# A change to a kernel

A Trainium2 kernel in raw Bass. Each change is traced through the code before it is run; then its result is given, and at the end why.

## The inputs

From the reference program:

~~~python
kernel_name = 'mk_flamingo_gated_d1_seqx_r8_68a506'
~~~

The reference program's inputs, by name, type and shape:

~~~text
x: float32 [8, 128, 256]
ctx_2048: float32 [8, 128, 256]
mask_Bx1x2048_fk1: float32 [8, 1, 256]
g_xattn: float32 [1]
g_ffn: float32 [1]
L0_xattn_Wq: float32 [128, 128]
L0_xattn_bq: float32 [128]
L0_xattn_Wk: float32 [128, 128]
L0_xattn_bk: float32 [128]
L0_xattn_Wv: float32 [128, 128]
L0_xattn_bv: float32 [128]
L0_ffn_W1: float32 [1024, 256]
L0_ffn_W2: float32 [256, 1024]
~~~

## The kernel

This version passes the check below. Parts that the changes do not touch are left out, as marked.

~~~python
from contextlib import ExitStack
import concourse.bass as bass
from concourse import mybir
F32 = mybir.dt.float32
BF16 = mybir.dt.bfloat16
F16 = mybir.dt.float16
ALU = mybir.AluOpType
ACT = mybir.ActivationFunctionType
AX_X = mybir.AxisListType.X
HD = 8
NEG = 1000000.0
EPS = 1e-5
ROUND = 1536.0
def gated_block(nc, x, ctx_in, mask, g_xattn, g_ffn, Wq, bq, Wk, bk, Wv, bv, W1, W2, out):
    B, C, T = x.shape
    H = C // HD
    FF = W1.shape[0]
    PAIRS = B // 2
# ... lines 19 to 25 stand in the diff
    NEG_FIRST = NEG * HD ** 0.5
    FC = FF // 128
    DC = T // 128
    PROBS = 4
    VEC = 3
    WN = FF * T
    VH = 32
    V_LEN = 2 * DC * H * VH
    O_COLS = (HP + 1) * HD
    with ExitStack() as ctx:
        def sb(name, shape, dt):
            return ctx.enter_context(nc.sbuf_tensor(name, shape, dt))
# ... lines 38 to 41 left out
        ps_exp = psum("ps_exp", [128, 2, 1024], F32)
        ps_max = psum("ps_max", [128, VEC, 512], F32)
        ps_pv = psum("ps_pv", [128, 512], F32)
        x_sb = sb("x_sb", [128, B, T], F32)
        c_sb = sb("c_sb", [128, PAIRS, 2 * T], F32)
        xn = sb("xn", [128, 2 * T], F32)
        mask_b = sb("mask_b", [128, B, T], F32)
        mask_t = sb("mask_t", [128, B, DC], F32)
        mask_s = sb("mask_s", [128, B, DC], F32)
# ... lines 51 to 59 stand in the diff
        row_by = sb("row_by", [128, 2], F32)
        k_mask0 = sb("k_mask0", [128, T], F32)
        bv_b = sb("bv_b", [128, 128], F32)
        gates = sb("gates", [128, 2], F32)
        tg = sb("tg", [128, 2], F32)
        ident = sb("ident", [128, 128], F32)
# ... lines 66 to 76 stand in the diff
        pv_sb = sb("pv_sb", [128, 2, T], F32)
        stats = sb("stats", [128, 2, 6], F32)
        mv = sb("mv", [128, 2, 2], F32)
        rstd = sb("rstd", [128, 2], F32)
        minus_half = sb("minus_half", [128, 2], F32)
        minus_one = sb("minus_one", [128, 1], F32)
        nmx = sb("nmx", [128, 4, DC, HP], F32)
        negm = sb("negm", [HP, T], F32)
# ... lines 85 to 93 left out
        w_nat = [sb(f"w{w + 1}_nat", [128, WN // 128], F32) for w in range(2)]
# ... lines 95 to 98 left out
        y = sb("y", [128, T], F32)
        yq = sb("yq", [128, T], F16)
# ... lines 101 to 111 stand in the diff
            ln2_stats y_ready y_max y_scale yq_ready tanh_done up_out h_max h_scale hq_ready stored
            w_sum w_scaled w_rounded w_quant w_copied dve pool""".split()
        S = {n: sem(n) for n in names}
# ... lines 115 to 134 stand in the diff
            return g % 2 == 1 and g < AHEAD
        MIX = ("q", "k", "shift", "y_turn", "h_turn")
# ... lines 137 to 148 left out
        exp_at = {u: n for n, u in enumerate(exp_order)}
        mix_order = [u for u in exp_order if u[0] in MIX]
        mix_at = {u: n for n, u in enumerate(mix_order)}
        FIRST_ORDER = [("k", 0), ("q", 0), ("k", 1), ("q", 1), ("k", 2), ("q", 2), ("k", 3), ("q", 3)]
        def first_bank(what, u):
            if u < 2:
                return {("k", 0): ps_pv[:], ("q", 0): ps_max[:, 2, :], ("k", 1): ps_exp[:, 1, 512:1024],
# ... lines 156 to 216 stand in the diff
            sp.wait_ge(S["stored"], 16 * B)
        @block.gpsimd
        def _(pool):
            n = [0]
            def link(ins):
                n[0] += 1
                ins.then_inc(S["pool"], 1)
                pool.wait_ge(S["pool"], n[0])
            def identity(eye):
# ... lines 226 to 254 stand in the diff
                nc.gpsimd.tensor_tensor(rows[:, 0, u, 0:T], rows[:, 0, u, 0:T], m, ALU.mult).then_inc(S["first_mask"], 1)
# ... lines 256 to 270 stand in the diff
                link(nc.gpsimd.affine_select(out=v, in_=v, compare_op=ALU.not_equal, fill=1.0, base=0,
                                             pattern=[[-16, 2], [-32, 4], [-1, HD]], channel_multiplier=1))
# ... lines 273 to 283 stand in the diff
                v = v_aug[:, p % 2, 16:16 + V_LEN].rearrange("s (i n) -> s i n", i=2 * DC)
                v = v.rearrange("s i (h d) -> s i h d", h=H)
                m = mask_s[:, 2 * p:2 * p + 2, :].rearrange("s b c -> s (b c)").unsqueeze(2).unsqueeze(3)
# ... lines 287 to 293 stand in the diff
                                                  rstd[:, i:i + 1], ALU.subtract, ALU.mult)
# ... lines 295 to 302 stand in the diff
                                        ALU.mult).then_inc(S["qk_ready"], 1)
            def normalise_y(b):
                pool.wait_ge(S["ln2_stats"], b + 1)
                link(inverse_std(mv2[:, 1:2], rstd2[:], minus_half[:, 0:1]))
                nc.gpsimd.tensor_scalar(y[:], x_sb[:, b, :], mv2[:, 0:1], rstd2[:], ALU.subtract, ALU.mult).then_inc(S["y_ready"], 1)
# ... lines 308 to 310 left out
            def quantise_y(b):
                at = [ys[:, b, i:i + 1] for i in range(4)]
                pool.wait_ge(S["y_max"], b + 1)
                quant_scale(at, 1e-5, 1.0 / 127.0)
                if b >= 1:
                    pool.wait_ge(S["exp_full"], exp_at[("y_turn", b - 1)] + 1)
# ... lines 317 to 326 stand in the diff
                    pool.wait_ge(S["exp_full"], exp_at[("h_turn", b - 1)] + 1)
                nc.gpsimd.tensor_scalar(hq[:], hb[:], at[3], ROUND, ALU.mult, ALU.add).then_inc(S["hq_ready"], 1)
# ... lines 329 to 338 stand in the diff
                        pair_normalise(i)
                    if what in ("k", "q"):
# ... lines 341 to 346 left out
                        quantise_y(i)
                    if what == "h_quant":
# ... lines 349 to 383 stand in the diff
                if p:
# ... lines 385 to 391 stand in the diff
                    act.wait_ge(S["w_sum"], i)
                nc.scalar.activation(hb[:], w_nat[i // 2][:, i % 2 * FF:(i % 2 + 1) * FF], ACT.Abs,
# ... lines 394 to 399 left out
            def copy_weights(w):
                n = exp_at[("w_turn", w)]
                act.wait_ge(S["exp_full"], n + 1)
                for half in range(2):
# ... lines 404 to 407 left out
                    else:
                        dst = w2T[:, 4 * half:4 * half + 4, :]
                        src = src.rearrange("f (c d) -> f c d", c=4)
                    nc.scalar.activation(dst, src, ACT.Copy, bias=-ROUND).then_inc(S["w_copied"], 1)
            for s in range(-AHEAD, LAST):
                if 0 <= s < SLOTS:
                    act.wait_ge(S["exp_full"], exp_at[("exp", s)] + 1)
                    if s >= PROBS:
# ... lines 416 to 423 stand in the diff
                    nc.scalar.activation(pv_sb[:, q // 2 % 2, :], ps_pv[:, 0:T], ACT.Copy).then_inc(S["pv_copied"], 1)
                for what, i in events(s):
                    if what in ("first2", "first3"):
                        evac_first("k", int(what[-1]))
# ... lines 428 to 434 stand in the diff
                        round_weights(i)
                    if what == "w_turn":
# ... lines 437 to 439 left out
                    if what in ("shift", "y_turn", "upa", "upb", "h_turn"):
                        n = exp_at[(what, i)]
                        bank = ps_exp[:, n % 2, :]
                        act.wait_ge(S["exp_full"], n + 1)
                    if what == "shift":
# ... lines 445 to 450 stand in the diff
                        nc.scalar.activation(yT[:], bank[:, 0:T // 2].bitcast(F16), ACT.Copy,
                                             bias=-ROUND).then_inc(S["mix_out"], 1)
# ... lines 453 to 458 left out
                    if what == "h_turn":
                        if i >= 1:
                            act.wait_ge(S["vec_full"], vec_at[("down", i - 1)] + 1)
                        nc.scalar.activation(hT[:], bank[:, 0:512].bitcast(F16), ACT.Copy, bias=-ROUND).then_inc(S["mix_out"], 1)
        @block.vector
        def _(dve):
            n = [0]
            def link(ins):
# ... lines 467 to 514 stand in the diff
                    dve.wait_ge(S["ld_bv"], 16)
                if p < 2:
                    dve.wait_ge(S["v_clear"], p + 1)
                else:
                    dve.wait_ge(S["pv_done"], QUADS // PAIRS * (p - 1))
                out_v = v_aug[:, p % 2, 16:16 + V_LEN].rearrange("s (i h d) -> s i h d", i=2 * DC, h=H)[:, :, :, 0:HD]
# ... lines 521 to 544 stand in the diff
                if g % 4 == 0 and n >= 4:
                    dve.wait_ge(S["exp_full"], exp_at[("shift", n - 4)] + 1)
# ... lines 547 to 591 left out
            def y_max(b):
                dve.wait_ge(S["y_ready"], b + 1)
                nc.vector.tensor_reduce(ys[:, b, 0:1], y[:], AX_X, ALU.max, apply_absolute_value=True).then_inc(S["y_max"], 1)
            def silu(b, half):
                at = exp_at[(("upa", "upb")[half], b)]
                here = slice(512 * half, 512 * half + 512)
# ... lines 598 to 606 stand in the diff
                dve.wait_ge(S["vec_full"], at + 1)
                nc.vector.scalar_tensor_tensor(out=x_sb[:, b, :], in0=ps_max[:, at % VEC, 0:T], scalar=hs[:, b, 4:5],
                                               in1=x_sb[:, b, :], op0=ALU.mult, op1=ALU.add).then_inc(S["vec_out"], 1)
            for s in range(-AHEAD, LAST):
# ... lines 611 to 618 left out
                for what, i in events(s):
# ... lines 620 to 635 left out
                    if what == "y_max":
                        y_max(i)
                    if what == "ha":
# ... lines 639 to 645 stand in the diff
        def _(pe):
            def turn_projection(what, loaded):
                pe.wait_ge(S[loaded], 16)
                nc.tensor.transpose(turn_bank[what][:, 0:128], wqkv[:, "qkv".index(what), :], ident[:]).then_inc(S["wT_ready"], 1)
            def project(what, p, bank):
                o = "qkv".index(what)
# ... lines 652 to 659 stand in the diff
                    if p:
                        pe.wait_ge(S["xn_ready"], p)
# ... lines 662 to 664 left out
                for j in range(2 * DC):
                    ins = nc.tensor.matmul(bank[:, j * 128:(j + 1) * 128], c_sb[:, p, j * 128:(j + 1) * 128],
                                           wT[:, 2, :], start=True, stop=True)
                return ins
            def project_first(what, u):
                o = "qk".index(what)
# ... lines 671 to 696 stand in the diff
                pe.wait_ge(S["ld_mflat"], 16)
                nc.tensor.transpose(turn_bank["m"][:, 0:B * DC], mflat[:], ident[0:16, 0:16]).then_inc(S["wT_ready"], 1)
            def take_vec(u):
# ... lines 700 to 705 stand in the diff
            def take_exp(u):
                n = exp_at[u]
                if n == 0:
                    pe.wait_ge(S["weights_T"], 2)
                elif n == 1:
                    pe.wait_ge(S["first_set"], 4)
                else:
                    what, i = exp_order[n - 2]
                    if what == "exp":
# ... lines 715 to 763 left out
            def attend(q, c):
                b, half = q // 4, q % 2
                if c == 0:
                    pe.wait_ge(S["exp_done"], 2 * q + 2)
                    pe.wait_ge(S["v_ready"], b // 2 + 1)
                    if half == 0 and q:
                        pe.wait_ge(S["pv_copied"], q // 2)
                for j in range(4):
                    h = 4 * (q % 4) + j
                    g = 2 * q + j // 2
                    o = (j % 2) * 512 + c * T
                    v0 = 16 + ((b % 2 * DC + c) * H + h) * VH - 16 * half
                    ins = nc.tensor.matmul(ps_pv[32 * j:32 * j + 32, 0:T], v_aug[:, b // 2 % 2, v0:v0 + 32],
                                           probs[:, g % PROBS, o:o + T], start=(half == 0 and c == 0), stop=(half == 1 and c == 1))
                if c == 1:
                    ins.then_inc(S["pv_done"], 1)
# ... lines 780 to 833 left out
            for s in range(-AHEAD, LAST):
# ... lines 835 to 843 left out
                for c in range(DC):
# ... lines 845 to 849 left out
                    if to_max:
                        for hh in range(2):
                            ins = max_scores(to_max[hh], g, hh, c)
                            if c == DC - 1:
                                ins.then_inc(S["vec_full"], 1)
                    if to_beside is not None:
                        for hh in range(2):
# ... lines 857 to 864 stand in the diff
                    if what == "first2":
                        pe.wait_ge(S["first_set"], 2)
                        project_first("k", 2)
                        project_first("q", 2)
                    if what == "first3":
                        pe.wait_ge(S["first_bias"], 2)
# ... lines 871 to 910 left out
~~~

## The check

Each version is built for the chip and then run in the instruction-level simulator with its race detector on. The run must end, and the outputs must be finite and agree with the reference within bounds. A version can fail by a data race, a semaphore race, a deadlock, NaN or inf, wrong values, a read of memory that it has not written, or a refusal by the build. The simulator fills memory that was never written with NaN and refuses most reads of bytes that still belong to an earlier tile. The race detector takes semaphore waits and drains, with what follows from them, as order. Queue order serves between TensorE's matmuls and transposes, except in the row-tile case below; on another engine it does not order a compute instruction's write after an earlier compute instruction's read, whatever the distance. It also counts as data races, when nothing orders them, two engines on one PSUM bank and 32-partition quadrant, reads included; two matmuls from different row tiles of one tiling mode into one bank and quadrant; and two Pool instructions in which different Q7 cores both read or both write the same 16 partitions, the cores being counted from each operand's start partition. A wait on an engine's compute instruction covers its earlier compute instructions. Most reads of SBUF or PSUM bytes last written under another tensor's name are refused, padding included.

## Change 1, to the kernel above

~~~diff
--- before.py
+++ after.py
@@ -19,7 +19,7 @@
     HP = H // 2
     SLOTS = B * HP
     QUADS = SLOTS // 2
-    AHEAD = 9
+    AHEAD = 7
     QH = H // 4
     MASK_ROW = HD
     SHIFT_ROW = HD + 1
@@ -51,9 +51,8 @@
         wqkv = sb("wqkv", [128, 3, 128], F32)
         wT = sb("wT", [128, 3, 128], F32)
         wT4 = sb("wT4", [128, 2, QH, 128], F32)
-        brow = sb("brow", [1, 2, QH, 128], F32)
-        brow_std = sb("brow_std", [1, 2, 128], F32)
-        unit = sb("unit", [1, 2], F32)
+        brow = sb("brow", [2 * QH, 128], F32)
+        brow_std = sb("brow_std", [2, 128], F32)
         biases = sb("biases", [128, 2 * QH + 2], F32)
         row_mask = sb("row_mask", [128, 1], F32)
         row_shift = sb("row_shift", [128, 1], F32)
@@ -66,11 +65,12 @@
         ident16 = sb("ident16", [128, 128], F16)
         ones = sb("ones", [128, 128], F32)
         sel = sb("sel", [128, O_COLS], F32)
-        q4 = sb("q4", [128, PAIRS, QH, 2 * T], F32)
-        k4 = sb("k4", [128, PAIRS, QH, 2 * T], F32)
+        q4 = sb("q4", [128, 2, QH, 2 * T], F32)
+        k4 = sb("k4", [128, 2, QH, 2 * T], F32)
         qk = sb("qk", [128, 2, 2 * T], F32)
         mrow = sb("mrow", [4, B * T], F32)
         one_t = sb("one_t", [4, 2 * T], F32)
+        zero_t = sb("zero_t", [4, 2 * T], F32)
         mflat = sb("mflat", [16, 128], F32)
         v_aug = sb("v_aug", [128, 2, V_LEN + VH], F32)
         probs = sb("probs", [128, PROBS, 1024], F32)
@@ -101,11 +101,11 @@
         yT = sb("yT", [128, T], BF16)
         ys = sb("ys", [128, B, 4], F32)
         hb = sb("hb", [128, FF], F32)
-        hs = sb("hs", [128, B, 5], F32)
+        hs = sb("hs", [128, B, 6], F32)
         hq = sb("hq", [128, FF], F16)
         hT = sb("hT", [128, FF], BF16)
-        names = """ld_x0 ld_x1 ld_x_rest ld_mask0 ld_mask_rest ld_mrow ld_mflat ld_wq ld_wk ld_wv ld_bias ld_bv ld_gates ld_w1 ld_w2
-            consts rows_clear rows_set mrow_ready wT_ready weights_T std_T v_T bias_std bias_full bias_ready mask_ready tg_ready
+        names = """ld_x0 ld_xe ld_x1 ld_x_rest ld_mask0 ld_mask1 ld_mask_rest ld_ce ld_mrow ld_mflat ld_wq ld_wk ld_wv ld_bias ld_bias_std ld_bv ld_gates ld_w1 ld_w2
+            consts rows_clear rows_set k_mask mrow_ready wT_ready weights_T std_T v_T bias_full bias_ready bias_std mask_ready tg_ready
             ln_stats rstd_ready xn_first xn_ready first_ready first_set first_bias first_mask qk_ready v_ready v_clear
             vec_full vec_out amax_out mix_out exp_full exp_done
             shift_in pv_done pv_copied
@@ -115,20 +115,21 @@
         ld_c = [sem(f"ctx_in{p}") for p in range(PAIRS)]
         qk_rows = [sem(f"qk_rows_in{p}") for p in range(PAIRS)]
         fixed_rows = [sem(f"fixed_rows_in{p}") for p in range(PAIRS)]
-        PAIR_EVENTS = {"clear": -16, "stats": -14, "xn": -12, "k": -10, "q": -9, "rows": -8}
-        FIRST_EVENTS = {"first2": -9, "k": -8, "first3": -7, "q": -7, "rows": -7, "turn_v": -6, "copy_v": -5, "v": -4}
-        V_AT = 8
-        HALF_EVENTS = {"shift": 5 - AHEAD}
-        ENTRY_EVENTS = {"att": 10, "back": 12, "y_max": 15, "y_quant": 15, "y_turn": 17, "upa": 18, "upb": 19, "ha": 19,
-                        "hb": 20, "h_quant": 20, "h_turn": 23, "down": 24}
-        W_EVENTS = {"w_sum0": 1, "w_sum1": 2, "w_sum2": 3, "w_sum3": 4, "w_total": 5, "w_round0": 6, "w_round1": 7,
-                    "w_clip0": 8, "w_round2": 8, "w_round3": 9, "w_turn0": 9, "w_clip1": 10, "w_turn1": 11}
-        LAST = HP * (B - 1) + 25
+        PAIR_EVENTS = {"fixed": -10, "stats": -10, "xn": -9, "k": -8, "rows_k": -7, "q": -6, "rows_q": -5}
+        FIRST_EVENTS = {"first2": -7, "k": -6, "q": -6, "first3": -5, "rows_k": -5, "rows_q": -5, "turn_v": -4, "copy_v": -4,
+                        "mrow": -4, "load_w": -4, "v": -3, "clear": -2}
+        V_AT = 3
+        HALF_EVENTS = {"shift": 4 - AHEAD}
+        ENTRY_EVENTS = {"att": 9, "back": 11, "y_max": 13, "y_quant": 13, "y_turn": 15, "upa": 16, "ha": 16, "ra": 17,
+                        "upb": 18, "hb": 18, "rb": 19, "h_quant": 19, "h_turn": 21, "down": 23}
+        W_EVENTS = {"w_sum0": 4, "w_sum1": 5, "w_sum2": 6, "w_sum3": 7, "w_total": 8, "w_round0": 9, "w_round1": 10,
+                    "w_clip0": 11, "w_round2": 11, "w_round3": 12, "w_turn0": 13, "w_clip1": 13, "w_turn1": 15}
+        LAST = HP * (B - 1) + 24
         def events(s):
-            use = [(w, 0) for w, at in FIRST_EVENTS.items() if s == at]
+            use = [(w, n) for n in range(2 * B) for w, at in HALF_EVENTS.items() if s == HP // 2 * n + at]
+            use += [(w, 0) for w, at in FIRST_EVENTS.items() if s == at]
             use += [(w, p) for p in range(1, PAIRS) for w, at in PAIR_EVENTS.items() if s == 16 * p - AHEAD + at]
             use += [("v", p) for p in range(1, PAIRS) if s == 16 * p - V_AT]
-            use += [(w, n) for n in range(2 * B) for w, at in HALF_EVENTS.items() if s == HP // 2 * n + at]
             use += [(w[:-1], int(w[-1])) if w[-1] in "0123" else (w, 0) for w, at in W_EVENTS.items() if s == at]
             return use + [(w, b) for b in range(B) for w, at in ENTRY_EVENTS.items() if s == HP * b + at]
         def beside(g):
@@ -156,61 +157,73 @@
                         ("q", 1): ps_exp[:, 1, 0:512]}[what, u][:, 0:T]
             return ps_pv[:, 0:T] if what == "k" else ps_pv[:, T:2 * T]
         turn_bank = {"k": ps_exp[:, 0, 0:512], "q": ps_exp[:, 0, 512:1024], "v": ps_pv[:], "m": ps_pv[:, 128:256]}
-        bias_bank = ps_exp[:, 1, 0:512]
+        bias_bank, std_bank = ps_max[:, 0, 0:2 * QH], ps_max[:, 1, 0:2]
         block = ctx.enter_context(nc.Block())
         def at_rows(rows, b, h):
-            return rows[32 * (h % 4):32 * (h % 4) + 32, b // 2, h // 4, (b % 2) * T:(b % 2 + 1) * T]
+            return rows[32 * (h % 4):32 * (h % 4) + 32, b // 2 % 2, h // 4, (b % 2) * T:(b % 2 + 1) * T]
         def columns(p):
             return slice(0 if p else T, 2 * T)
         @block.sync
         def _(sp):
-            sp.dma_start(mflat[:], mask.rearrange("b o (c s) -> (b o c) s", s=128)).then_inc(S["ld_mflat"], 16)
-            sp.dma_start(x_sb[:, 0:2, :], x[0:2].rearrange("b c t -> c b t")).then_inc(S["ld_x0"], 16)
-            sp.dma_start(wqkv[:, 1, :], Wk).then_inc(S["ld_wk"], 16)
-            sp.dma_start(wqkv[:, 0, :], Wq).then_inc(S["ld_wq"], 16)
+            def load_x(b0, b1, done):
+                sp.dma_start(x_sb[:, b0:b1, :], x[b0:b1].rearrange("b c t -> c b t")).then_inc(done, 16)
             def load_mask(b0, b1, done):
                 sp.dma_start(mask_b[:, b0:b1, :].rearrange("p b t -> p (b t)"),
                              mask[b0:b1].rearrange("b o t -> o (b t)").to_broadcast([128, (b1 - b0) * T])).then_inc(done, 16)
-            load_mask(0, 2, S["ld_mask0"])
-            sp.dma_start(mrow[:], mask.rearrange("b o t -> o (b t)").to_broadcast([4, B * T])).then_inc(S["ld_mrow"], 16)
-            sp.dma_start(wqkv[:, 2, :], Wv).then_inc(S["ld_wv"], 16)
-            sp.dma_start(x_sb[:, 2:4, :], x[2:4].rearrange("b c t -> c b t")).then_inc(S["ld_x1"], 16)
-            load_mask(2, B, S["ld_mask_rest"])
-            sp.dma_start(x_sb[:, 4:B, :], x[4:B].rearrange("b c t -> c b t")).then_inc(S["ld_x_rest"], 16)
-            for p in range(2, PAIRS):
+            def load_ctx(p):
                 sp.dma_start(c_sb[:, p, :].rearrange("c (b t) -> c b t", b=2),
                              ctx_in[2 * p:2 * p + 2].rearrange("b c t -> c b t")).then_inc(ld_c[p], 16)
             def fixed(p):
-                sp.wait_ge(S["rows_clear"], p + 1)
-                sp.wait_ge(S["mrow_ready"], 1)
+                if p < 2:
+                    sp.wait_ge(S["rows_clear"], p + 1)
+                else:
+                    sp.wait_ge(S["exp_full"], exp_at[("exp", 2 * HP * (p - 1) - 1)] + 1)
+                sp.wait_ge(S["mrow_ready"], 1 + (p > 0))
                 at, b0 = columns(p), 2 * p + 1 - (p > 0)
                 every = [4, QH, (2 * p + 2 - b0) * T]
                 of = mask[b0:2 * p + 2].rearrange("b o t -> o (b t)").unsqueeze(1)
-                sp.dma_start(q4[MASK_ROW::32, p, :, at], of.to_broadcast(every)).then_inc(fixed_rows[p], 16)
-                sp.dma_start(k4[MASK_ROW::32, p, :, at],
+                sp.dma_start(q4[MASK_ROW::32, p % 2, :, at], of.to_broadcast(every)).then_inc(fixed_rows[p], 16)
+                sp.dma_start(k4[MASK_ROW::32, p % 2, :, at],
                              mrow[:, b0 * T:(2 * p + 2) * T].unsqueeze(1).to_broadcast(every)).then_inc(fixed_rows[p], 16)
-                sp.dma_start(k4[SHIFT_ROW::32, p, :, at], one_t[:, at].unsqueeze(1).to_broadcast(every)).then_inc(fixed_rows[p], 16)
-            def qk_to_rows(p):
-                sp.wait_ge(S["rows_clear"], p + 1)
-                at = columns(p)
-                for o, rows in ((1, k4), (0, q4)):
-                    sp.wait_ge(S["qk_ready"], 2 * p + 2 - o)
-                    for j in range(4):
-                        sp.dma_start(rows[32 * j:32 * j + HD, p, :, at], qk[32 * j:32 * j + 32, o, at]).then_inc(qk_rows[p], 16)
-            def shift_rows(n):
-                sp.wait_ge(S["mix_out"], mix_at[("shift", n)] + 1)
-                b, u = n // 2, n % 2 * 2
-                dst = q4[SHIFT_ROW::32, b // 2, u:u + 2, (b % 2) * T:(b % 2 + 1) * T]
-                sp.dma_start(dst, negm[:]).then_inc(S["shift_in"], 16)
+                rows, of = (k4, one_t) if p < 2 else (q4, zero_t)
+                sp.dma_start(rows[SHIFT_ROW::32, p % 2, :, at], of[:, at].unsqueeze(1).to_broadcast(every)).then_inc(fixed_rows[p], 16)
+            def qk_to_rows(what, p):
+                at, o = columns(p), "qk".index(what)
+                rows = (q4, k4)[o]
+                sp.wait_ge(S["qk_ready"], 2 * p + 2 - o)
+                for j in range(4):
+                    sp.dma_start(rows[32 * j:32 * j + HD, p % 2, :, at], qk[32 * j:32 * j + 32, o, at]).then_inc(qk_rows[p], 16)
+            load_x(0, 1, S["ld_x0"])
+            sp.dma_start(wqkv[:, 1, :], Wk).then_inc(S["ld_wk"], 16)
+            load_mask(0, 1, S["ld_mask0"])
+            load_x(1, 2, S["ld_xe"])
+            sp.dma_start(mrow[:], mask.rearrange("b o t -> o (b t)").to_broadcast([4, B * T])).then_inc(S["ld_mrow"], 16)
+            load_mask(1, 2, S["ld_mask1"])
+            sp.dma_start(mflat[:], mask.rearrange("b o (c s) -> (b o c) s", s=128)).then_inc(S["ld_mflat"], 16)
+            sp.dma_start(wqkv[:, 2, :], Wv).then_inc(S["ld_wv"], 16)
+            for o, g in ((0, g_xattn), (1, g_ffn)):
+                sp.dma_start(gates[:, o:o + 1], g.rearrange("(o c) -> o c", o=1).to_broadcast([128, 1])).then_inc(S["ld_gates"], 16)
+            sp.dma_start(bv_b[:], bv.rearrange("(o c) -> o c", o=1).to_broadcast([128, 128])).then_inc(S["ld_bv"], 16)
             fixed(0)
+            load_x(2, 4, S["ld_x1"])
+            load_ctx(1)
+            load_mask(2, B, S["ld_mask_rest"])
+            load_x(4, B, S["ld_x_rest"])
+            for p in range(2, PAIRS):
+                load_ctx(p)
             for s in range(-AHEAD, SLOTS):
                 for what, n in events(s):
-                    if what == "clear":
+                    if what == "fixed":
                         fixed(n)
-                    if what == "rows":
-                        qk_to_rows(n)
-                    if what == "shift":
-                        shift_rows(n)
+                    if what == "rows_k":
+                        qk_to_rows("k", n)
+                    if what == "rows_q":
+                        qk_to_rows("q", n)
+                    if what == "load_w":
+                        sp.dma_start(w_nat[0].rearrange("p (c d) -> p c d", c=FC),
+                                     W1.rearrange("(c p) d -> p c d", p=128)).then_inc(S["ld_w1"], 16)
+                        sp.dma_start(w_nat[1].rearrange("p (a f) -> p a f", a=DC),
+                                     W2.rearrange("(a p) f -> p a f", p=128)).then_inc(S["ld_w2"], 16)
             for b in range(B):
                 sp.wait_ge(S["vec_out"], vec_at[("down", b)] + 1)
                 sp.dma_start(out[b], x_sb[:, b, :]).then_inc(S["stored"], 16)
@@ -226,29 +239,28 @@
                 link(nc.gpsimd.memset(eye[:], 0.0))
                 nc.gpsimd.affine_select(out=eye[:], in_=eye[:], compare_op=ALU.not_equal, fill=1.0, base=0,
                                         pattern=[[-1, 128]], channel_multiplier=1).then_inc(S["consts"], 1)
+            nc.gpsimd.memset(brow_std[:], 0.0)
+            link(nc.gpsimd.memset(brow[:], 0.0))
+            nc.gpsimd.memset(brow[:, MASK_ROW::32], 1.0)
+            nc.gpsimd.memset(brow[0:QH, SHIFT_ROW::32], 1.0).then_inc(S["consts"], 1)
             identity(ident)
-            link(nc.gpsimd.memset(brow[:], 0.0))
-            nc.gpsimd.memset(brow[:, :, :, MASK_ROW::32], 1.0)
-            nc.gpsimd.memset(brow[:, 1, :, SHIFT_ROW::32], 1.0)
-            nc.gpsimd.memset(unit[:, 0:1], HD ** -0.5)
-            nc.gpsimd.memset(unit[:, 1:2], 1.0).then_inc(S["consts"], 1)
             nc.gpsimd.memset(wT4[:], 0.0).then_inc(S["consts"], 1)
             nc.gpsimd.memset(minus_half[:], -0.5)
             nc.gpsimd.memset(one_t[:], 1.0)
+            nc.gpsimd.memset(zero_t[:], 0.0)
             def inverse_std(var, r, minus):
                 link(nc.gpsimd.tensor_scalar(r, var, EPS, None, ALU.add))
                 return nc.gpsimd.tensor_tensor(r, r, minus, ALU.pow)
+            def entry_std(i):
+                pool.wait_ge(S["ln_stats"], i + 1)
+                inverse_std(mv[:, i, 1:2], rstd[:, i:i + 1], minus_half[:, 0:1]).then_inc(S["rstd_ready"], 1)
             def pair_std(p):
-                pool.wait_ge(S["ln_stats"], p + 1)
+                pool.wait_ge(S["ln_stats"], p + 2)
                 if p == 1:
                     pool.wait_ge(S["xn_first"], 2)
                 if p >= 2:
                     pool.wait_ge(S["xn_ready"], p - 1)
                 inverse_std(mv[:, :, 1], rstd[:], minus_half[:]).then_inc(S["rstd_ready"], 1)
-            pair_std(0)
-            identity(ident16)
-            nc.gpsimd.memset(ones[:], 1.0).then_inc(S["consts"], 1)
-            nc.gpsimd.memset(minus_one[:], -1.0).then_inc(S["consts"], 1)
             def mask_first(what, u):
                 pool.wait_ge(S["first_bias"], FIRST_ORDER.index((what, u)) - 3)
                 rows, m = (q4, mask_b[:, 0, :]) if what == "q" else (k4, k_mask0[:])
@@ -256,15 +268,6 @@
             def clear_rows(p):
                 nc.gpsimd.memset(k4[:, p, :, columns(p)], 0.0)
                 nc.gpsimd.memset(q4[:, p, :, columns(p)], 0.0).then_inc(S["rows_clear"], 1)
-            clear_rows(0)
-            pool.wait_ge(S["rows_set"], 1)
-            for what, u in FIRST_ORDER[4:6]:
-                mask_first(what, u)
-            def rest_of_prologue():
-                for what, u in FIRST_ORDER[6:]:
-                    mask_first(what, u)
-                set_sel()
-                clear_v()
             def set_sel():
                 link(nc.gpsimd.memset(sel[:], 0.0))
                 v = sel[:, 0:HP * HD].rearrange("p (i j d) -> p i j d", i=2, j=4)
@@ -273,11 +276,18 @@
                 v = sel[:, HP * HD:O_COLS].rearrange("p (i j) -> p i j", i=2)
                 nc.gpsimd.affine_select(out=v, in_=v, compare_op=ALU.not_equal, fill=1.0, base=-HD,
                                         pattern=[[-16, 2], [-32, 4]], channel_multiplier=1).then_inc(S["consts"], 1)
-            def clear_v():
-                for i in range(2):
-                    link(nc.gpsimd.memset(v_aug[:, i], 0.0))
-                    ins = nc.gpsimd.memset(v_aug[:, i, 16:16 + V_LEN].rearrange("s (n d) -> s n d", d=VH)[:, :, HD:HD + 1], 1.0)
-                    ins.then_inc(S["v_clear"], 1)
+            def clear_v(i):
+                link(nc.gpsimd.memset(v_aug[:, i], 0.0))
+                ins = nc.gpsimd.memset(v_aug[:, i, 16:16 + V_LEN].rearrange("s (n d) -> s n d", d=VH)[:, :, HD:HD + 1], 1.0)
+                ins.then_inc(S["v_clear"], 1)
+            clear_rows(0)
+            for i in range(2):
+                entry_std(i)
+            pool.wait_ge(S["xn_first"], 2)
+            identity(ident16)
+            nc.gpsimd.memset(ones[:], 1.0).then_inc(S["consts"], 1)
+            nc.gpsimd.memset(minus_one[:], -1.0).then_inc(S["consts"], 1)
+            clear_v(0)
             def mask_v(p):
                 pool.wait_ge(S["mask_ready"], 1)
                 pool.wait_ge(S["vec_out"], vec_at[("v", p)] + 1)
@@ -287,7 +297,7 @@
                 v = v[:, :, :, 0:HD]
                 nc.gpsimd.tensor_tensor(v, v, m.to_broadcast([128, 2 * DC, H, HD]), ALU.mult).then_inc(S["v_ready"], 1)
             def pair_normalise(p):
-                pool.wait_ge(S["rstd_ready"], p + 1)
+                pool.wait_ge(S["rstd_ready"], p + 2)
                 pool.wait_ge(S["exp_full"], exp_at[("q", p - 1)] + 1)
                 for i in range(2):
                     ins = nc.gpsimd.tensor_scalar(xn[:, i * T:(i + 1) * T], x_sb[:, 2 * p + i, :], mv[:, i, 0:1],
@@ -295,8 +305,8 @@
                 ins.then_inc(S["xn_ready"], 1)
             def mask_qk(what, p):
                 o = "qk".index(what)
-                if p == 1:
-                    pool.wait_ge(S["ld_mask_rest"], 16)
+                if p < 2:
+                    pool.wait_ge(S["ld_mask_rest"] if p else S["ld_mask1"], 16)
                 pool.wait_ge(S["mix_out"], mix_at[(what, p)] + 1)
                 at, b0 = columns(p), 2 * p + 1 - (p > 0)
                 nc.gpsimd.tensor_tensor(qk[:, o, at], qk[:, o, at], mask_b[:, b0:2 * p + 2, :].rearrange("p b t -> p (b t)"),
@@ -317,10 +327,11 @@
                 nc.gpsimd.tensor_scalar(yq[:], y[:], at[2], ROUND, ALU.mult, ALU.add).then_inc(S["yq_ready"], 1)
                 nc.gpsimd.tensor_scalar(at[3], at[1], half_mean[:], None, ALU.mult).then_inc(S["y_scale"], 1)
             def quantise_h(b):
-                at = [hs[:, b, i:i + 1] for i in range(5)]
+                at = [hs[:, b, i:i + 1] for i in range(6)]
                 step = ys[:, b, 3:4]
-                pool.wait_ge(S["h_max"], b + 1)
-                link(nc.gpsimd.tensor_scalar(at[1], at[0], step, 1e-5, ALU.mult, ALU.max))
+                pool.wait_ge(S["h_max"], 2 * b + 2)
+                link(nc.gpsimd.tensor_scalar(at[1], at[0], at[5], step, ALU.max, ALU.mult))
+                link(nc.gpsimd.tensor_scalar(at[1], at[1], 1e-5, None, ALU.max))
                 link(nc.gpsimd.tensor_tensor(at[2], at[1], minus_one[:], ALU.pow))
                 link(nc.gpsimd.tensor_scalar(at[3], at[2], step, 127.0, ALU.mult, ALU.mult))
                 if b >= 1:
@@ -329,10 +340,13 @@
                 nc.gpsimd.tensor_scalar(at[4], at[1], gate_mean[:], None, ALU.mult).then_inc(S["h_scale"], 1)
             for s in range(-AHEAD, LAST):
                 for what, i in events(s):
-                    if what == "first3":
-                        rest_of_prologue()
+                    if what in ("first2", "first3"):
+                        mask_first("k", int(what[-1]))
+                        mask_first("q", int(what[-1]))
                     if what == "clear":
-                        clear_rows(i)
+                        clear_rows(1)
+                        clear_v(1)
+                        set_sel()
                     if what == "stats":
                         pair_std(i)
                     if what == "xn":
@@ -349,35 +363,54 @@
                         quantise_h(i)
         @block.scalar
         def _(act):
-            def load_ctx(p):
-                act.dma_start(c_sb[:, p, :].rearrange("c (b t) -> c b t", b=2),
-                              ctx_in[2 * p:2 * p + 2].rearrange("b c t -> c b t")).then_inc(ld_c[p], 16)
-            load_ctx(0)
+            def load_entry(b, done):
+                act.dma_start(c_sb[:, b // 2, b % 2 * T:(b % 2 + 1) * T], ctx_in[b]).then_inc(done, 16)
+            load_entry(0, ld_c[0])
+            act.dma_start(wqkv[:, 0, :], Wq).then_inc(S["ld_wq"], 16)
+            act.wait_ge(S["consts"], 1)
+            for o, bvec in ((1, bk), (0, bq)):
+                act.dma_start(brow[QH * (1 - o):QH * (2 - o), :].rearrange("u (j r) -> u j r", j=4)[:, :, 0:HD],
+                              bvec.rearrange("(u j d) -> u j d", u=QH, d=HD)).then_inc(S["ld_bias"], 16)
             act.wait_ge(S["consts"], 2)
+            nc.scalar.activation(tg[:], ident[:, 0:2], ACT.Tanh).then_inc(S["tg_ready"], 1)
             for o, bvec in ((1, bk), (0, bq)):
-                act.dma_start(brow[:, o, :, :].rearrange("p u (j r) -> p (u j) r", j=4)[:, :, 0:HD],
-                              bvec.rearrange("(o n d) -> o n d", o=1, d=HD)).then_inc(S["ld_bias"], 16)
-            act.dma_start(bv_b[:], bv.rearrange("(o c) -> o c", o=1).to_broadcast([128, 128])).then_inc(S["ld_bv"], 16)
-            for o, g in ((0, g_xattn), (1, g_ffn)):
-                act.dma_start(gates[:, o:o + 1], g.rearrange("(o c) -> o c", o=1).to_broadcast([128, 1])).then_inc(S["ld_gates"], 16)
-            load_ctx(1)
-            act.dma_start(w_nat[0].rearrange("p (c d) -> p c d", c=FC),
-                          W1.rearrange("(c p) d -> p c d", p=128)).then_inc(S["ld_w1"], 16)
-            act.dma_start(w_nat[1].rearrange("p (a f) -> p a f", a=DC),
-                          W2.rearrange("(a p) f -> p a f", p=128)).then_inc(S["ld_w2"], 16)
-            act.wait_ge(S["ld_bias"], 32)
-            for o in range(2):
-                nc.scalar.activation(brow_std[:, o, :].rearrange("p (j d u) -> p u j d", j=4, u=QH),
-                                     brow[:, o, :, :].rearrange("p u (j r) -> p u j r", j=4)[:, :, :, 0:HD],
-                                     ACT.Copy).then_inc(S["bias_std"], 1)
+                act.dma_start(brow_std[1 - o:2 - o, :].rearrange("o (jd u) -> o jd u", u=QH),
+                              bvec.rearrange("(o u jd) -> o jd u", o=1, u=QH)).then_inc(S["ld_bias_std"], 16)
+            load_entry(1, S["ld_ce"])
+            def turn_q():
+                act.wait_ge(S["consts"], 3)
+                act.wait_ge(S["wT_ready"], 2)
+                src = turn_bank["q"][:, 0:128].rearrange("c (u j d) -> c u j d", u=QH, j=4)
+                dst = wT4[:, 0, :, :].rearrange("c u (j r) -> c u j r", j=4)[:, :, :, 0:HD]
+                nc.scalar.activation(dst, src, ACT.Copy, scale=HD ** -0.5).then_inc(S["weights_T"], 1)
+            def std_weights():
+                act.wait_ge(S["weights_T"], 2)
+                for o in (1, 0):
+                    src = wT4[:, o, :, :].rearrange("c u (j r) -> c u j r", j=4)[:, :, :, 0:HD]
+                    dst = wT[:, o, :].rearrange("c (j d u) -> c u j d", j=4, u=QH)
+                    nc.scalar.activation(dst, src, ACT.Copy).then_inc(S["std_T"], 1)
+            def std_biases():
+                act.wait_ge(S["bias_full"], 2)
+                for o in (1, 0):
+                    ins = nc.scalar.activation(biases[:, 2 * QH + 1 - o:2 * QH + 2 - o], std_bank[:, 1 - o:2 - o], ACT.Copy,
+                                               scale=1.0 if o else HD ** -0.5)
+                ins.then_inc(S["bias_std"], 1)
+            turn_q()
+            act.wait_ge(S["ld_mask0"], 16)
+            act.wait_ge(S["rows_set"], 1)
+            nc.scalar.activation(k_mask0[:], mask_b[:, 0, :], ACT.Identity, bias=row_by[:, 1:2],
+                                 scale=row_by[:, 0:1]).then_inc(S["k_mask"], 1)
             act.wait_ge(S["ld_mrow"], 16)
-            nc.scalar.activation(mrow[:], mrow[:], ACT.Copy, bias=-NEG, scale=NEG).then_inc(S["mrow_ready"], 1)
+            nc.scalar.activation(mrow[:, T:2 * T], mrow[:, T:2 * T], ACT.Copy, bias=-NEG, scale=NEG).then_inc(S["mrow_ready"], 1)
+            std_weights()
+            std_biases()
             def evac_first(what, u):
                 o = "qk".index(what)
                 act.wait_ge(S["first_ready"], 2 * u + 2)
                 nc.scalar.activation((k4 if o else q4)[:, 0, u, 0:T], first_bank(what, u), ACT.Identity,
-                                     bias=biases[:, QH * o + u:QH * o + u + 1]).then_inc(S["first_bias"], 1)
+                                     bias=biases[:, QH * (1 - o) + u:QH * (1 - o) + u + 1]).then_inc(S["first_bias"], 1)
             act.wait_ge(S["bias_ready"], 1)
+            act.wait_ge(S["bias_std"], 1)
             def add_bias(what, p):
                 o, n = "qk".index(what), exp_at[(what, p)]
                 act.wait_ge(S["exp_full"], n + 1)
@@ -385,7 +418,7 @@
                     act.wait_ge(qk_rows[p - 1], 16 * 8)
                 at = columns(p)
                 nc.scalar.activation(qk[:, o, at], ps_exp[:, n % 2, at], ACT.Identity,
-                                     bias=biases[:, 2 * QH + o:2 * QH + o + 1]).then_inc(S["mix_out"], 1)
+                                     bias=biases[:, 2 * QH + 1 - o:2 * QH + 2 - o]).then_inc(S["mix_out"], 1)
             def sum_weights(i):
                 act.wait_ge(S["ld_w2"] if i >= 2 else S["ld_w1"], 16)
                 if i:
@@ -416,8 +449,8 @@
                         act.wait_ge(S["pv_done"], (s - PROBS) // 2 + 1)
                     nc.scalar.activation(probs[:, s % PROBS, :], ps_exp[:, exp_at[("exp", s)] % 2, :],
                                          ACT.Exp).then_inc(S["exp_done"], 1)
-                if s >= 5 and s % 4 == 1 and s < SLOTS + 2:
-                    q = (s - 3) // 2
+                if s >= 4 and s % 4 == 0 and s <= SLOTS:
+                    q = (s - 2) // 2
                     act.wait_ge(S["pv_done"], q + 1)
                     if q // 4:
                         act.wait_ge(S["vec_full"], vec_at[("att", q // 4 - 1)] + 1)
@@ -428,7 +461,11 @@
                         evac_first("q", int(what[-1]))
                     if what == "turn_v":
                         act.wait_ge(S["ld_gates"], 32)
+                        act.wait_ge(S["tg_ready"], 1)
                         nc.scalar.activation(tg[:], gates[:], ACT.Tanh).then_inc(S["tg_ready"], 1)
+                    if what == "mrow":
+                        nc.scalar.activation(mrow[:, 2 * T:], mrow[:, 2 * T:], ACT.Copy, bias=-NEG,
+                                             scale=NEG).then_inc(S["mrow_ready"], 1)
                     if what == "w_sum":
                         sum_weights(i)
                     if what == "w_round":
@@ -445,6 +482,10 @@
                         if i >= 1:
                             act.wait_ge(S["shift_in"], 16 * i)
                         nc.scalar.activation(negm[:], bank[0:HP, 0:T], ACT.Copy).then_inc(S["mix_out"], 1)
+                        act.wait_ge(S["mix_out"], mix_at[("shift", i)] + 1)
+                        b, u = i // 2, i % 2 * 2
+                        act.dma_start(q4[SHIFT_ROW::32, b // 2 % 2, u:u + 2, (b % 2) * T:(b % 2 + 1) * T],
+                                      negm[:]).then_inc(S["shift_in"], 16)
                     if what == "y_turn":
                         if i >= 1:
                             act.wait_ge(S["exp_full"], exp_at[("upb", i - 1)] + 1)
@@ -467,48 +508,42 @@
                 n[0] += 1
                 ins.then_inc(S["dve"], 1)
                 dve.wait_ge(S["dve"], n[0])
+            def entry_stats(i):
+                dve.wait_ge(S["ld_xe"] if i else S["ld_x0"], 16)
+                link(nc.vector.bn_stats(stats[:, i, :], x_sb[:, i, :]))
+                nc.vector.bn_aggr(mv[:, i, :], stats[:, i, :]).then_inc(S["ln_stats"], 1)
             def pair_stats(p):
-                dve.wait_ge(S["ld_x_rest"] if p >= 2 else S["ld_x1"] if p else S["ld_x0"], 16)
+                dve.wait_ge(S["ld_x_rest"] if p >= 2 else S["ld_x1"], 16)
                 if p >= 2:
                     dve.wait_ge(S["xn_ready"], p - 1)
                 for i in range(2):
                     link(nc.vector.bn_stats(stats[:, i, :], x_sb[:, 2 * p + i, :]))
                 nc.vector.bn_aggr(mv[:, 0, :], stats[:, 0, :])
                 nc.vector.bn_aggr(mv[:, 1, :], stats[:, 1, :]).then_inc(S["ln_stats"], 1)
-            dve.wait_ge(S["consts"], 1)
+            dve.wait_ge(S["consts"], 2)
             nc.vector.tensor_reduce(row_mask[:], ident[:, MASK_ROW::32], AX_X, ALU.add)
             link(nc.vector.tensor_reduce(row_shift[:], ident[:, SHIFT_ROW::32], AX_X, ALU.add))
             link(nc.vector.tensor_scalar(row_by[:, 0:1], row_mask[:], NEG_FIRST - 1.0, 1.0, ALU.mult, ALU.add))
             nc.vector.tensor_tensor(row_by[:, 0:1], row_by[:, 0:1], row_shift[:], ALU.subtract)
             nc.vector.scalar_tensor_tensor(out=row_by[:, 1:2], in0=row_mask[:], scalar=-NEG_FIRST, in1=row_shift[:],
-                                           op0=ALU.mult, op1=ALU.add)
-            pair_stats(0)
-            def turn_projection(o):
-                dve.wait_ge(S["wT_ready"], (2, 1, 4)[o])
-                src = turn_bank["qkv"[o]][:, 0:128]
-                if o < 2:
-                    by = HD ** -0.5 if o == 0 else 1.0
-                    src = src.rearrange("c (u j d) -> c u j d", u=QH, j=4)
-                    dst = wT4[:, o, :, :].rearrange("c u (j r) -> c u j r", j=4)[:, :, :, 0:HD]
-                    nc.vector.tensor_scalar(dst, src, by, None, ALU.mult).then_inc(S["weights_T"], 1)
-                else:
-                    nc.vector.tensor_copy(wT[:, 2, :], src).then_inc(S["v_T"], 1)
-            def std_weights():
-                for o in (1, 0):
-                    src = wT4[:, o, :, :].rearrange("c u (j r) -> c u j r", j=4)[:, :, :, 0:HD]
-                    dst = wT[:, o, :].rearrange("c (j d u) -> c u j d", j=4, u=QH)
-                    nc.vector.tensor_copy(dst, src).then_inc(S["std_T"], 1)
-            def normalise_first():
-                dve.wait_ge(S["rstd_ready"], 1)
-                for i in range(2):
-                    nc.vector.tensor_scalar(xn[:, i * T:(i + 1) * T], x_sb[:, i, :], mv[:, i, 0:1],
-                                            rstd[:, i:i + 1], ALU.subtract, ALU.mult).then_inc(S["xn_first"], 1)
+                                           op0=ALU.mult, op1=ALU.add).then_inc(S["rows_set"], 1)
+            entry_stats(0)
+            def turn_k():
+                dve.wait_ge(S["consts"], 3)
+                dve.wait_ge(S["wT_ready"], 1)
+                src = turn_bank["k"][:, 0:128].rearrange("c (u j d) -> c u j d", u=QH, j=4)
+                dst = wT4[:, 1, :, :].rearrange("c u (j r) -> c u j r", j=4)[:, :, :, 0:HD]
+                nc.vector.tensor_copy(dst, src).then_inc(S["weights_T"], 1)
+            def normalise_first(i):
+                dve.wait_ge(S["rstd_ready"], i + 1)
+                nc.vector.tensor_scalar(xn[:, i * T:(i + 1) * T], x_sb[:, i, :], mv[:, i, 0:1],
+                                        rstd[:, i:i + 1], ALU.subtract, ALU.mult).then_inc(S["xn_first"], 1)
             def set_first(what, u):
                 o = "qk".index(what)
                 dve.wait_ge(S["first_ready"], FIRST_ORDER.index((what, u)) + 1)
                 rows, m = (k4, k_mask0[:]) if o else (q4, mask_b[:, 0, :])
                 nc.vector.scalar_tensor_tensor(out=rows[:, 0, u, 0:T], in0=first_bank(what, u),
-                                               scalar=biases[:, QH * o + u:QH * o + u + 1],
+                                               scalar=biases[:, QH * (1 - o) + u:QH * (1 - o) + u + 1],
                                                in1=m, op0=ALU.add, op1=ALU.mult).then_inc(S["first_set"], 1)
             def add_bias_v(p, src):
                 if p == 0:
@@ -521,24 +556,23 @@
                 in_v = src.rearrange("s (i h d) -> s i h d", i=2 * DC, h=H)
                 bias = bv_b[:].rearrange("s (i h d) -> s i h d", i=1, h=H).to_broadcast([128, 2 * DC, H, HD])
                 nc.vector.tensor_tensor(out_v, in_v, bias, ALU.add).then_inc(S["vec_out"], 1)
-            dve.wait_ge(S["consts"], 3)
-            turn_projection(1)
-            turn_projection(0)
+            turn_k()
+            entry_stats(1)
+            normalise_first(0)
+            dve.wait_ge(S["bias_full"], 1)
+            nc.vector.tensor_copy(biases[:, 0:QH], bias_bank[:, 0:QH])
+            nc.vector.tensor_scalar(biases[:, QH:2 * QH], bias_bank[:, QH:2 * QH], HD ** -0.5, None, ALU.mult).then_inc(S["bias_ready"], 1)
+            normalise_first(1)
+            dve.wait_ge(S["bias_ready"], 1)
             dve.wait_ge(S["ld_mask0"], 16)
-            nc.vector.tensor_scalar(k_mask0[:], mask_b[:, 0, :], row_by[:, 0:1], row_by[:, 1:2],
-                                    ALU.mult, ALU.add).then_inc(S["rows_set"], 1)
-            normalise_first()
-            dve.wait_ge(S["bias_full"], 2 * QH + 2)
-            nc.vector.tensor_copy(biases[:], bias_bank[:, 0:2 * QH + 2]).then_inc(S["bias_ready"], 1)
-            dve.wait_ge(S["bias_ready"], 1)
-            dve.wait_ge(S["rows_set"], 1)
+            dve.wait_ge(S["k_mask"], 1)
             for what, u in FIRST_ORDER[0:4]:
                 set_first(what, u)
-            std_weights()
             def copy_v():
-                turn_projection(2)
+                dve.wait_ge(S["wT_ready"], 4)
+                nc.vector.tensor_copy(wT[:, 2, :], turn_bank["v"][:, 0:128]).then_inc(S["v_T"], 1)
                 link(nc.vector.tensor_copy(mask_t[:].rearrange("s b c -> s (b c)"), turn_bank["m"][:, 0:B * DC]))
-                dve.wait_ge(S["tg_ready"], 1)
+                dve.wait_ge(S["tg_ready"], 2)
                 nc.vector.tensor_scalar(mask_s[:], mask_t[:], tg[:, 0:1], None, ALU.mult).then_inc(S["mask_ready"], 1)
             def half_free(g):
                 n = g // 4
@@ -598,9 +632,10 @@
                 dve.wait_ge(S["tanh_done"], 2 * b + half + 1)
                 nc.vector.scalar_tensor_tensor(out=hb[:, here], in0=hb[:, here], scalar=1.0, in1=ps_exp[:, at % 2, 0:512],
                                                op0=ALU.add, op1=ALU.mult).then_inc(S["up_out"], 1)
-            def silu_max(b):
-                dve.wait_ge(S["up_out"], 2 * b + 2)
-                nc.vector.tensor_reduce(hs[:, b, 0:1], hb[:], AX_X, ALU.max, apply_absolute_value=True).then_inc(S["h_max"], 1)
+            def silu_max(b, half):
+                dve.wait_ge(S["up_out"], 2 * b + half + 1)
+                nc.vector.tensor_reduce(hs[:, b, 5 * half:5 * half + 1], hb[:, 512 * half:512 * half + 512], AX_X, ALU.max,
+                                        apply_absolute_value=True).then_inc(S["h_max"], 1)
             def add_ffn(b):
                 at = vec_at[("down", b)]
                 dve.wait_ge(S["h_scale"], b + 1)
@@ -639,7 +674,8 @@
                         silu(i, 0)
                     if what == "hb":
                         silu(i, 1)
-                        silu_max(i)
+                    if what in ("ra", "rb"):
+                        silu_max(i, int(what == "rb"))
                     if what == "down":
                         add_ffn(i)
         @block.tensor
@@ -652,8 +688,12 @@
                 at = columns(p)
                 if what != "q":
                     pe.wait_ge(ld_c[p], 16)
+                    if p == 0:
+                        pe.wait_ge(S["ld_ce"], 16)
                 if what in "kq" and p == 0:
                     pe.wait_ge(S["std_T"], 2 - o)
+                if what == "q" and p == 0:
+                    pe.wait_ge(S["xn_first"], 2)
                 if what == "v" and p == 0:
                     pe.wait_ge(S["v_T"], 1)
                 if what == "q":
@@ -671,26 +711,18 @@
                 pe.wait_ge(S["weights_T"], 2 - o)
                 if what == "q":
                     pe.wait_ge(S["xn_first"], 1)
-                if (what, u) == ("q", 1):
-                    pe.wait_ge(S["bias_ready"], 1)
                 nc.tensor.matmul(first_bank(what, u), wT4[:, o, u, :], c_sb[:, 0, 0:T] if o else xn[:, 0:T],
                                  start=True, stop=True).then_inc(S["first_ready"], 1)
-            def turn_biases():
-                pe.wait_ge(S["ld_bias"], 32)
-                for o in range(2):
-                    for u in range(QH):
-                        nc.tensor.matmul(bias_bank[:, QH * o + u:QH * o + u + 1], brow[:, o, u, :], unit[:, o:o + 1],
-                                         start=True, stop=True).then_inc(S["bias_full"], 1)
-                    pe.wait_ge(S["bias_std"], o + 1)
-                    nc.tensor.matmul(bias_bank[:, 2 * QH + o:2 * QH + o + 1], brow_std[:, o, :], unit[:, o:o + 1],
-                                     start=True, stop=True).then_inc(S["bias_full"], 1)
-            pe.wait_ge(S["consts"], 1)
+            pe.wait_ge(S["consts"], 2)
             turn_projection("k", "ld_wk")
             turn_projection("q", "ld_wq")
-            turn_biases()
+            pe.wait_ge(S["ld_bias"], 32)
+            nc.tensor.transpose(bias_bank, brow[:], ident[0:2 * QH, 0:2 * QH]).then_inc(S["bias_full"], 1)
             pe.wait_ge(ld_c[0], 16)
             for what, u in FIRST_ORDER[0:4]:
                 project_first(what, u)
+            pe.wait_ge(S["ld_bias_std"], 32)
+            nc.tensor.transpose(std_bank, brow_std[:], ident[0:2, 0:2]).then_inc(S["bias_full"], 1)
             def turn_v():
                 pe.wait_ge(S["first_bias"], 4)
                 turn_projection("v", "ld_wv")
@@ -700,6 +732,8 @@
                 n = vec_at[u]
                 if n >= VEC:
                     pe.wait_ge(S["vec_out"], n - VEC + 1)
+                elif n == 1:
+                    pe.wait_ge(S["bias_std"], 1)
                 elif n == 2:
                     pe.wait_ge(S["first_set"], 2)
                 return ps_max[:, n % VEC, :]
@@ -857,8 +891,9 @@
                             ins = max_scores(to_beside[:, 512 * hh:512 * hh + 512], g + 1, hh, c)
                         if c == DC - 1:
                             ins.then_inc(S["exp_full"], 1)
-                if 2 <= s < SLOTS + 2:
-                    attend(s // 2 - 1, s % 2)
+                if s % 2 == 0 and 2 <= s <= SLOTS:
+                    attend(s // 2 - 1, 0)
+                    attend(s // 2 - 1, 1)
                 for what, i in events(s):
                     if what == "w_total":
                         weight_totals()
~~~

### Trace

1. The hunks, in order.
- AHEAD goes from 9 to 7.
- `brow` becomes [2*QH, 128] and `brow_std` becomes [2, 128]. `unit` goes.
- `q4`/`k4` shrink from PAIRS to 2 slots. `zero_t` is new.
- `hs` gets a sixth column.
- Semaphores added: ld_xe, ld_mask1, ld_ce, ld_bias_std, k_mask.
- The event tables change.
- `bias_bank`, `std_bank` move to ps_max banks 0 and 1. `at_rows` takes `b // 2 % 2`.
- sync: loads are reordered, `fixed` gets a slot-reuse wait, `qk_to_rows` is split, and weight loads arrive.
- gpsimd: brow is set first, statistics run per entry, `clear_v(i)` is split, and the h maximum takes two halves.
- scalar: bias loads, `turn_q`, `std_weights`, `std_biases`, k_mask0, mrow in two parts, and the shift DMA.
- vector: `entry_stats`, `turn_k`, `normalise_first(i)`, bias copies, and `silu_max` by halves.
- tensor: biases by transpose, new waits in `project` and `take_vec`, and `attend` on even slots.

2. Two-slot q4/k4. Can pair 2 overwrite rows that pair 0 still needs? With H = 16, HP = 8 and 16 slots a pair, `fixed(2)` waits `exp_full` for `("exp", 2 * HP * (p - 1) - 1)`, which is slot 15, the last of pair 0. That PE increment covers pair 0's earlier reads. `rows_k` (16p-14) and `rows_q` (16p-12) come after `fixed` (16p-17) in the sync program, so they inherit that wait. The shift row of q4 must return to zero, and `zero_t` does that. k4's shift row stays 1, because `qk_to_rows` writes only `32 * j:32 * j + HD`. The count of fixed-row DMAs stays at three. Closed by the slot-15 wait.

3. `zero_t`, `one_t`, `mrow`. Both constants are memset on Pool ahead of `clear_rows(0)`, whose `rows_clear` the sync engine awaits. `mrow[:, T:2 * T]` gives `mrow_ready` 1, which is all that `fixed(0)` reads (b0 = 1). `mrow[:, 2 * T:]` gives 2, which `fixed(1)` awaits. Clear.
`qk_to_rows` drops its `rows_clear` wait. It still awaits `qk_ready`, a Pool increment, and Pool issues `clear_rows` earlier (pair 1's clear is at -2, its k at 1). A wait on Pool's instruction covers its earlier ones, so this closes.

4. Bias layout. k takes brow rows 0:4 and q rows 4:8. `brow[0:QH, SHIFT_ROW::32]` sets the k rows only. Consumers index `QH * (1 - o) + u`, so k is 0..3 and q is 4..7, and q is scaled by `HD ** -0.5` in the copy. `brow_std` holds b[u*32+jd] at jd*4+u, matching wT's "(j d u)". Its source has a strided last dim, which the Trainium skill describes as one descriptor per element, so it is slow but expressible. The two transposes write [128,8] and [128,2] into separate banks. Values agree.

5. PSUM reuse of those banks. Vector reads bank 0 and ScalarE bank 1. `take_vec` waits `bias_std` for n == 1. For n == 0 the new wait is absent. The score matmul reads k4 and q4 made by `set_first`, which follows `dve.wait_ge(S["bias_ready"], 1)`, but the score code's own wait stands in lines left out. No finding is taken here.

6. Weight transposes. Previously both copies into wT4 ran on VectorE, k then q, each with `.then_inc(S["weights_T"], 1)`. Now `turn_k` on VectorE has
`nc.vector.tensor_copy(dst, src).then_inc(S["weights_T"], 1)`
and `turn_q` on ScalarE has
`nc.scalar.activation(dst, src, ACT.Copy, scale=HD ** -0.5).then_inc(S["weights_T"], 1)`.
The reader keeps `pe.wait_ge(S["weights_T"], 2 - o)`: 1 for k (o = 1) and 2 for q. Can the value 1 come from the q copy?

7. What stands before each increment.
VectorE: `consts` 2, the row_by chain, `entry_stats(0)` with its wait on `ld_x0`, then `consts` 3 and `wT_ready` 1.
ScalarE: `consts` 1 and 2, the tanh, DMA issues, then `consts` 3 and `wT_ready` 2.
`wT_ready` 2 says that PE transposed k and q; it says nothing about VectorE having copied k. Between the two copies there is no wait either way: `turn_q` awaits nothing from VectorE, and `turn_k` nothing from ScalarE. The overview page of the Trainium skill calls the engines parallel and synchronised only through semaphores. With x entry 0 late, ScalarE can raise `weights_T` to 1 first.

8. Does anything else on PE order the k copy before `project_first("k", 0)`? PE's path is `consts` 2, two transposes with `ld_wk` and `ld_wq`, `ld_bias` 32, the brow transpose, `ld_c[0]`, then `weights_T` 1. None is a VectorE increment. So the matmul `wT4[:, o, u, :]` with o = 1 may read slots holding only the memset zeros, or slots being written. The wait for 1 can be met by either of two unordered increments. It is a semaphore race by the check's definition, and the wT4[:, 1] access behind it is unordered too.

9. The other waits on it: `std_weights` on ScalarE, q's projection and `take_exp` for n == 0 await 2, the full total, so they are sound. The other newly moved counters have one incrementing engine: `bias_std`, `std_T`, `mrow_ready` and `tg_ready` are ScalarE's, and `bias_full` is PE's. `ld_bias`, `ld_bias_std` and `ld_gates` take two DMAs each and are awaited at 32, the total.

10. Remaining places. The shift DMA waits on `mix_out` before reading negm, and the next write of negm waits `shift_in` 16*i, so those DMAs are serial. tg's second write waits `tg_ready` 1, and VectorE reads it at 2. `h_max` rises twice per entry and `quantise_h` awaits 2b+2; columns 0 and 5 carry the halves. `normalise_first(1)` waits `rstd_ready` 2, and PE's standard q projection waits `xn_first` 2. `attend` issues c = 0 then c = 1 of the same quad. No circular wait appears at startup in the printed lines.

11. Weighing. The ambiguous `weights_T` wait is in the prologue, met on every run at the first k projection, and does not depend on which copy wins a given simulation, since nothing orders the two increments. The wT4 data race is its consequence and ranks second. The forecast is a semaphore race on `weights_T`.

Verdict before the run: it fails with a semaphore race (chance of passing: 5 in 100).

### Result

The version was refused by the build.

~~~text
ValueError: Your last dimension for in_L0_xattn_bk ap.ap=[[1, 32], [32, 4]] isn't contiguous! This results in O(n) DMAs for 1 element each. Fix or silence with `dma_start(..., allow_slow_non_contiguous=True)` or `with nc.allow_non_contiguous_dma(reason=...)`, which add [1, 1] padding
  line 943, in kernel: gated_block(nc, *args)
  line 364, in gated_block: @block.scalar
  line 377, in _: act.dma_start(brow_std[1 - o:2 - o, :].rearrange("o (jd u) -> o jd u", u=QH),
~~~

## Trying a fix

The build refuses `bvec.rearrange("(o u jd) -> o jd u", o=1, u=QH)`: its last two dims are [1, 32] and [32, 4], so the innermost runs over `u` in steps of 32 elements, one element per transfer. The change set this off by filling `brow_std` by DMA; ScalarE permuted on chip before. Step 4 saw the stride but took it as permitted. This repair is to load bias rows contiguously and must still supply b[u*32+jd] at jd*4+u. A strided destination would only move the one-element runs, so a staged row and a ScalarE copy serve. No other printed DMA added by the change has this slip. Hidden behind the refusal is steps 6 to 8's `weights_T` fault: here `turn_q` is to wait for `turn_k`'s increment; as it stands PE's wait for 1 is ambiguous.

~~~diff
--- before.py
+++ after.py
@@ -54,4 +54,5 @@
         brow = sb("brow", [2 * QH, 128], F32)
         brow_std = sb("brow_std", [2, 128], F32)
+        brow_nat = sb("brow_nat", [2, 128], F32)
         biases = sb("biases", [128, 2 * QH + 2], F32)
         row_mask = sb("row_mask", [128, 1], F32)
@@ -106,5 +107,5 @@
         hT = sb("hT", [128, FF], BF16)
         names = """ld_x0 ld_xe ld_x1 ld_x_rest ld_mask0 ld_mask1 ld_mask_rest ld_ce ld_mrow ld_mflat ld_wq ld_wk ld_wv ld_bias ld_bias_std ld_bv ld_gates ld_w1 ld_w2
-            consts rows_clear rows_set k_mask mrow_ready wT_ready weights_T std_T v_T bias_full bias_ready bias_std mask_ready tg_ready
+            consts rows_clear rows_set k_mask mrow_ready wT_ready weights_T std_T v_T bias_full bias_ready bias_std std_row mask_ready tg_ready
             ln_stats rstd_ready xn_first xn_ready first_ready first_set first_bias first_mask qk_ready v_ready v_clear
             vec_full vec_out amax_out mix_out exp_full exp_done
@@ -375,10 +376,10 @@
             nc.scalar.activation(tg[:], ident[:, 0:2], ACT.Tanh).then_inc(S["tg_ready"], 1)
             for o, bvec in ((1, bk), (0, bq)):
-                act.dma_start(brow_std[1 - o:2 - o, :].rearrange("o (jd u) -> o jd u", u=QH),
-                              bvec.rearrange("(o u jd) -> o jd u", o=1, u=QH)).then_inc(S["ld_bias_std"], 16)
+                act.dma_start(brow_nat[1 - o:2 - o, :], bvec.rearrange("(o c) -> o c", o=1)).then_inc(S["ld_bias_std"], 16)
             load_entry(1, S["ld_ce"])
             def turn_q():
                 act.wait_ge(S["consts"], 3)
                 act.wait_ge(S["wT_ready"], 2)
+                act.wait_ge(S["weights_T"], 1)
                 src = turn_bank["q"][:, 0:128].rearrange("c (u j d) -> c u j d", u=QH, j=4)
                 dst = wT4[:, 0, :, :].rearrange("c u (j r) -> c u j r", j=4)[:, :, :, 0:HD]
@@ -391,4 +392,7 @@
                     nc.scalar.activation(dst, src, ACT.Copy).then_inc(S["std_T"], 1)
             def std_biases():
+                act.wait_ge(S["ld_bias_std"], 32)
+                nc.scalar.activation(brow_std[:].rearrange("o (jd u) -> o jd u", u=QH),
+                                     brow_nat[:].rearrange("o (u jd) -> o jd u", u=QH), ACT.Copy).then_inc(S["std_row"], 1)
                 act.wait_ge(S["bias_full"], 2)
                 for o in (1, 0):
@@ -722,5 +726,5 @@
             for what, u in FIRST_ORDER[0:4]:
                 project_first(what, u)
-            pe.wait_ge(S["ld_bias_std"], 32)
+            pe.wait_ge(S["std_row"], 1)
             nc.tensor.transpose(std_bank, brow_std[:], ident[0:2, 0:2]).then_inc(S["bias_full"], 1)
             def turn_v():
~~~

Both bias loads now have unit-step rows, and the copy gives `wT`'s order before PE transposes it. `std_row` comes from ScalarE before its wait on `bias_full`, and PE's first four projections need nothing later from ScalarE, so no cycle is closed. With `turn_q` behind `turn_k`, `weights_T` 1 can only mean k. The new row takes 512 bytes per partition. The main risk is another fault in the large change, perhaps against left-out lines, which the build refusal hid. Chance of passing: 77 in 100.

The patched version passed the check.

The run confirms that the contiguous loads build and that the permuted row gives correct values; the patched version was not run on a chip. The patch cures the refusal by moving the permutation on chip. The added `weights_T` wait was not tested alone, so that hunk is not proven by the run. It makes the q copy follow the k copy, giving up their overlap; separate semaphores would have kept it.

## Why change 1 failed

The rule that refuses is the builder's own, as the message puts it: in raw Bass, a DMA's last dimension must be contiguous unless the call or its context permits otherwise. The DMA page of the Trainium skill gives the cost, one descriptor per element, and advises a contiguous last dimension. Before the change, `brow_std` was filled by a ScalarE copy from `brow`, whose own load ended in the contiguous `d`, so no DMA carried the permutation.

On a chip. The build refuses this version, so no program exists and nothing reaches a chip.

The trace in hindsight. Step 4 reached the place and closed it wrongly with "so it is slow but expressible". It took a statement of cost as leave to build, though refusal by the build is among the check's failures, and the printed `dma_start` carries no permission.

Step 11 then ranked a simulator fault first, although a build refusal precedes any run.

The shared `weights_T` of steps 6 to 8 follows from the printed code: two engines increment it with no order between them, and PE's wait for 1 accepts either. The refusal kept it from being run.

The counts in steps 2, 3 and 9 recount correctly.

To carry over. When a change adds or rewrites a DMA, work out the step of the last dimension of its source and of its destination; if one is not 1, look for the explicit permission in or around the call before ranking any run-time fault.
